# A change to a kernel

A Trainium2 kernel in Tile for eight cores. Each change is traced through the code before it is run; then its result is given, and at the end why.

## The inputs

From the reference program:

~~~python
kernel_name = 'mk_macaron_d1_jaxref_r2_a18db4'
~~~

The reference program's inputs, by name, type and shape, before any split over the cores:

~~~text
L0_attn_x: bfloat16 [8, 1024, 512]
L0_attn_Wq: bfloat16 [256, 512]
L0_attn_Wk: bfloat16 [256, 512]
L0_attn_Wv: bfloat16 [512, 512]
L0_attn_Wog: bfloat16 [512, 512]
L0_attn_Wi: bfloat16 [8, 512]
L0_attn_bi: bfloat16 [8]
L0_attn_Wf: bfloat16 [8, 512]
L0_attn_bf: bfloat16 [8]
L0_attn_ln_w: bfloat16 [512]
L0_attn_ln_b: bfloat16 [512]
L0_attn_Wout: bfloat16 [512, 512]
L0_ffn_U1: bfloat16 [512, 128]
L0_ffn_V1: bfloat16 [128, 2048]
L0_ffn_b1: bfloat16 [2048]
L0_ffn_U2: bfloat16 [2048, 128]
L0_ffn_V2: bfloat16 [128, 512]
L0_ffn_b2: bfloat16 [512]
~~~

## The kernel

This version passes the check below. Parts that the changes do not touch are left out, as marked.

~~~python
import numpy as np
import ml_dtypes
from concourse import bass, mybir
from concourse.libnrt import (
    PhysicalAddress,
    get_dma_mask_from_physical,
    logical_to_physical_core_id,
)
A = mybir.ActivationFunctionType
O = mybir.AluOpType
F32 = mybir.dt.float32
BF = mybir.dt.bfloat16
RING = ("core_a", "core_b", "hbm")
T = 1024
D = 512
NB = 2
TB = T // NB
NH = 8
CH = 128
GELU = A.Gelu_apprx_tanh
# ... lines 21 to 30 left out
def build(tc, ins, outs, comm=True):
    nc = tc.nc
    V, S, G, PE, SP = nc.vector, nc.scalar, nc.gpsimd, nc.tensor, nc.sync
    pid = nc.sync.partition_id() if comm else None
    out = outs[0]
    x = ins["L0_attn_x"]
    ident_np = np.eye(128, dtype=ml_dtypes.bfloat16)
    cf = np.zeros((128, 384), np.float32)
    cf[:, 0:128] = np.eye(128)
    cf[:, 128:256] = 15.0 * np.triu(np.ones((128, 128)))
    cf[:, 256:384] = 15.0
    bm = np.zeros((128, 4, 65), ml_dtypes.bfloat16)
    for j in range(4):
        bm[32 * j : 32 * j + 32, j] = 1
    ident_d = nc.inline_tensor(ident_np, name="c_ident")
    cf_d = nc.inline_tensor(cf, name="c_cf")
    sel = np.zeros((24, 8), ml_dtypes.bfloat16)
    dl = np.zeros((24, 8, TB), ml_dtypes.bfloat16)
    for i in range(3):
        for h in range(8):
            sel[8 * i + h, h] = 1
            dl[8 * i + h, h] = 1
    sel_d = nc.inline_tensor(sel, name="c_sel")
    dl_d = nc.inline_tensor(dl.reshape(24, 8 * TB), name="c_dl")
    bm_d = nc.inline_tensor(bm.reshape(128, 260), name="c_bm")
    n_scr = nc.dram_tensor("n_scr", [NB, 24, TB], BF)
    g_scr = nc.dram_tensor("g_scr", [NB, 8, TB], F32)
    from contextlib import ExitStack
    with ExitStack() as es:
        sb = es.enter_context(tc.tile_pool(name="sb", bufs=1))
        ps = es.enter_context(tc.tile_pool(name="ps", bufs=1, space=bass.MemoryType.PSUM))
# ... lines 62 to 70 stand in the diff
        U1 = t([128, 4, 128], name="U1")
        V1 = t([128, 2048], name="V1")
        U2 = t([128, 16, 128], name="U2")
        V2 = t([128, D], name="V2")
        rowsA = t([16, 128], name="rowsA")
        rowsB = t([12, 128], name="rowsB")
        sels = t([24, 8], name="sels")
        cfs = t([128, 384], F32, name="cfs")
        bms = t([128, 260], name="bms")
        wA = t([128, D], name="wA")
        wB = t([128, D], name="wB")
# ... lines 82 to 97 stand in the diff
        SP.dma_start(out=wB[0:64], in_=ins["L0_attn_Wog"][:, :])
# ... lines 99 to 104 stand in the diff
        SP.dma_start(out=sels[:], in_=sel_d[:])
        SP.dma_start(out=bms[:], in_=bm_d[:])
        SP.dma_start(out=bG[:, 0:8], in_=ins["L0_attn_bi"].rearrange("(o a) -> o a", o=1).broadcast_to([128, 8]))
        SP.dma_start(out=bG[:, 8:16], in_=ins["L0_attn_bf"].rearrange("(o a) -> o a", o=1).broadcast_to([128, 8]))
        SP.dma_start(out=b2b[:], in_=ins["L0_ffn_b2"].rearrange("(o a) -> o a", o=1))
        idf, tri, on15 = cfs[:, 0:128], cfs[:, 128:256], cfs[:, 256:384]
        ones = t([128, 128], name="ones")
        V.memset(ones[:], 1.0)
        om = t([128, 128], name="om")
        V.memset(om[:], 1.0 / 512)
        warm = t([128, 1], name="warm")
        S.activation(warm[:], ones[:, 0:1], GELU)
        mhalf = t([128, 8], F32, name="mhalf")
# ... lines 118 to 163 stand in the diff
        def ffn_q(pT, n, name, res):
            q = ps.tile([128, n], F32, name="pQ", tag="Q", bufs=1)
            hts = []
            for fb in range(16):
                hp = pH([128, n])
                ht = t([128, n], name="h" + name, tag="h", bufs=6)
                PE.matmul(hp[:], lhsT=V1[:, fb * 128 : fb * 128 + 128], rhs=pT[:], start=True, stop=True)
                gelus.append(S.activation(ht[:], hp[:], GELU, bias=b1[:, fb : fb + 1]))
                hts.append(ht)
                if fb >= 2:
                    PE.matmul(q[:], lhsT=U2[:, fb - 2], rhs=hts[fb - 2][:], start=fb == 2, stop=False)
                yield
            for fb in (14, 15):
                PE.matmul(q[:], lhsT=U2[:, fb], rhs=hts[fb][:], start=False, stop=fb == 15)
            qT = t([128, n], name="qT" + name, tag="qT", bufs=2)
            V.tensor_scalar(qT[:], q[:], 0.5, None, O.mult)
# ... lines 180 to 193 stand in the diff
                for k in range(2):
                    for c in range(4):
                        dbl = dp * 2 + k
                        PE.transpose(p[:, k, c * 128 : c * 128 + 128], xn_[b][:, c, dbl * 128 : dbl * 128 + 128], ident[:])
                if dp == 0:
# ... lines 199 to 206 stand in the diff
            qT = res[0]
            x1T = t([128, 4, TB], name=f"x1T{b}")
            for dbl in range(4):
                p = pH([128, TB])
                PE.matmul(p[:], lhsT=V2[:, dbl * 128 : dbl * 128 + 128], rhs=qT[:], start=True, stop=True)
# ... lines 212 to 218 stand in the diff
        u1m = t([128, 128], name="u1m")
        V.tensor_copy(u1m[:], p[:])
        U1c = t([128, 4, 128], name="U1c")
        V.tensor_tensor(U1c[:], U1[:], u1m[:].unsqueeze(1).broadcast_to([128, 4, 128]), O.subtract)
        b1 = t([128, 16], F32, name="b1")
# ... lines 224 to 229 stand in the diff
        wall = t([128, 8, 1024], name="wall", tag="big0")
        wv4 = wall[:].rearrange("p r (d c) -> p d r c", d=4)
        mineW = t([128, 1024], name="mineW")
        wpk = t([128, 8192], name="wpk", tag="big2")
        def wview(o, n):
            return wpk[:, o : o + 4 * n].rearrange("p (d c) -> p d c", d=4)
        wk, wq = wview(0, 256), wview(1024, 256)
        wog, wo, wv = wview(2048, 512), wview(4096, 512), wview(6144, 512)
        wgT = t([128, 4, 16], name="wgT")
        b2bh = t([1, D], name="b2bh")
        def center(w, n, scale_rows):
            st = t([128, 6], F32, name="cst", bufs=3)
            mv = t([128, 2], F32, name="cmv", bufs=3)
            V.bn_stats(st[0:n], w[0:n])
            V.bn_aggr(mv[0:n], st[0:n])
            V.tensor_scalar(w[0:n], w[0:n], mv[0:n, 0:1], None, O.subtract)
            for (a, b, s) in scale_rows:
                V.tensor_scalar(w[a:b], w[a:b], s, None, O.mult)
        center(wA, 128, [(0, 32, 32.0**-0.5)])
        center(wB, 64, [])
        V.tensor_scalar(wB[64:128], wB[64:128], 0.5, None, O.mult)
        for half in range(2):
            p = pX([128, 2, 256], BF)
            for k in range(2):
                dbl = half * 2 + k
                PE.transpose(p[:, k, 0:128], wA[:, dbl * 128 : dbl * 128 + 128], ident[:])
                PE.transpose(p[:, k, 128:256], wB[:, dbl * 128 : dbl * 128 + 128], ident[:])
            V.tensor_copy(mineW[:, half * 512 : half * 512 + 512].rearrange("p (a b) -> p a b", a=2), p[:])
        if comm:
            with tc.collective(replica_groups=[list(range(8))], shared_outs=[wall[:]], sems=1) as cc:
                cc.remote_dma_broadcast_einops(wall[:], mineW[:], remote_sem=cc.sems[0], repeat="R p f -> S p R f")
                cc.wait_inc(cc.sems[0], 16, acquire=[wall[:]])
        else:
            for r in range(8):
                SP.dma_start(out=wall[:, r], in_=mineW[:])
        def prep2():
            for b in range(NB):
                SP.dma_start(out=RB[b][0:24], in_=dl_d[:].rearrange("p (a b) -> p a b", a=8))
            for h in range(8):
                G.memset(qpad[:, h], 0.0)
            center(wG, 16, [])
            p = pX([128, 4, 16], BF)
            for dbl in range(4):
                PE.transpose(p[:, dbl], wG[0:16, dbl * 128 : dbl * 128 + 128], ident[0:16, 0:16])
            V.tensor_copy(wgT[:], p[:])
            G.tensor_scalar(b2bh[:], b2b[:], 0.5, None, O.mult)
            yield
            for dst, a, n in ((wk, 32, 32), (wq, 0, 32), (wv, 64, 64), (wog, 128, 64), (wo, 192, 64)):
                for dbl in range(4):
                    E = V if n == 32 or dbl % 2 == 0 else G
                    E.tensor_copy(dst[:, dbl].rearrange("p (r c) -> p r c", c=n), wv4[:, dbl, :, a : a + n])
                yield
        qpad = t([128, 8, T], name="qpad", tag="big1")
        vx = t([128, 8, 8, 65], name="vx", tag="big3")
        G.memset(vx[:, :, :, 64:65], 1.0)
        kT = t([128, 2, T], name="kT")
        qT_ = t([128, 2, T], name="qT_")
# ... lines 287 to 294 stand in the diff
        G.memset(LB[:], 1.0)
        RB = [t([27, 8, TB], name=f"RB{b}") for b in range(NB)]
        DT = t([128, 8, 8, 128], name="DT", tag="big0")
        gb = {}
# ... lines 299 to 329 stand in the diff
            V.scalar_tensor_tensor(a_[:], th[:, cs, 0:8], 15.0, Fs[:], O.mult, O.subtract)
            yield
            aS = t([128, 4, 3, 8], name="aS", bufs=2)
            ar = t([128, 4, 8], F32, name="ar", bufs=2)
            V.tensor_copy(aS[:, :, 0], a_[:])
            V.tensor_tensor(aS[:, :, 1], a_[:], aS[:, :, 0], O.subtract)
            V.tensor_tensor(ar[:], a_[:], aS[:, :, 0], O.subtract)
            V.tensor_tensor(aS[:, :, 2], ar[:], aS[:, :, 1], O.subtract)
            pa = pX([24, 4, 128], BF)
            for c in range(4):
                PE.transpose(pa[:, c], aS[:, c].rearrange("p a b -> p (a b)"), ident[:])
            tok = slice(b * TB, b * TB + TB)
            V.tensor_copy(LB[0:24, tok], pa[:].rearrange("p a b -> p (a b)"))
            pm = pX([8, TB])
            PE.matmul(pm[:], lhsT=sels[:], rhs=LB[0:24, tok], start=True, stop=True)
            m0 = 1 + b * TB
            V.tensor_tensor_scan(
                MT[:, m0 : m0 + TB],
                z8[:].broadcast_to([8, TB]),
                pm[:],
                MT[:, m0 - 1 : m0],
                O.add,
                O.max,
            )
            gd = t([8, 4, 128], F32, name="gd", bufs=2)
            mpv = MT[:, b * TB : b * TB + TB].rearrange("p (a b) -> p a b", b=128)[:, :, 0:1].broadcast_to([8, 4, 128])
            V.tensor_tensor(gd[:], mpv, MT[:, m0 : m0 + TB].rearrange("p (a b) -> p a b", b=128), O.subtract)
            gds[b] = gd
            yield
            pmn = pX([128, 4, 8])
            for c in range(4):
                PE.matmul(pmn[:, c], lhsT=MT[:, m0 + c * 128 : m0 + c * 128 + 128], rhs=idf[0:8, 0:8], start=True, stop=True)
            nS = t([128, 4, 3, 8], name="nS", bufs=2)
            nr = t([128, 4, 8], F32, name="nr", bufs=2)
            V.tensor_scalar(nS[:, :, 0], pmn[:], -1.0, None, O.mult)
            V.scalar_tensor_tensor(nr[:], pmn[:], -1.0, nS[:, :, 0], O.mult, O.subtract)
            V.tensor_copy(nS[:, :, 1], nr[:])
            V.tensor_tensor(nS[:, :, 2], nr[:], nS[:, :, 1], O.subtract)
            pn = pX([24, 4, 128], BF)
            for c in range(4):
                PE.transpose(pn[:, c], nS[:, c].rearrange("p a b -> p (a b)"), ident[:])
            nT = t([24, TB], name="nT", bufs=2)
            V.tensor_copy(nT[:], pn[:].rearrange("p a b -> p (a b)"))
            for i in range(3):
                SP.dma_start(out=RB[b][24 + i : 25 + i], in_=nT[8 * i : 8 * i + 8, :])
            V.tensor_tensor(mt[:, cs], pmn[:], Fs[:], O.add)
            yield
        def attn_exp(b, pX):
            cs = slice(b * 4, b * 4 + 4)
            gd = gds[b]
            exps.append(S.activation(gd[:], gd[:], A.Exp))
            SP.dma_start(out=g_scr[b], in_=gd[:].rearrange("p a b -> p (a b)"))
            g_bc = t([128, 2, TB], F32, name=f"gbc{b}", tag="gbc", bufs=2)
            for gi in range(2):
                for j in range(4):
                    SP.dma_start(
                        out=g_bc[32 * j : 32 * j + 32, gi],
                        in_=g_scr[b, 4 * gi + j : 4 * gi + j + 1].broadcast_to([32, TB]),
                    )
            gb[b] = g_bc
            exps.append(S.activation(emt[:, cs], mt[:, cs], A.Exp, scale=-1.0))
            for c in range(4):
                ci = b * 4 + c
                for gi in range(2):
                    p = pX([128, 4, 128])
                    PE.matmul(
                        p[:],
                        lhsT=LB[:, ci * 128 : ci * 128 + 128],
                        rhs=RB[b][:, 4 * gi : 4 * gi + 4, c * 128 : c * 128 + 128],
                        start=True,
                        stop=True,
                    )
                    exps.append(S.activation(DT[:, ci, 4 * gi : 4 * gi + 4], p[:], A.Exp))
                G.affine_select(DT[:, ci], DT[:, ci], [[0, 8], [1, 128]], O.is_ge, 0.0, base=0, channel_multiplier=-1)
                yield
        def attn_proj(b, pX):
            xh = xhs[b]
            ts_ = slice(b * TB, b * TB + TB)
            for w, dst in ((wk, kT), (wq, qT_)):
                for gi in range(2):
                    p = pX([128, TB])
                    for dbl in range(4):
                        PE.matmul(p[:], lhsT=w[:, dbl, gi * 128 : gi * 128 + 128], rhs=xh[:, dbl], start=dbl == 0, stop=dbl == 3)
                    S.activation(dst[:, gi, ts_], p[:], A.Copy)
                    yield
            for j in range(4):
                SP.dma_start(
                    out=qpad[32 * j : 32 * j + 32, j::4, ts_],
                    in_=qT_[32 * j : 32 * j + 32, :, ts_],
                )
            for c in range(4):
                p = pX([128, 8, 64])
                for dbl in range(4):
                    PE.matmul(p[:], lhsT=xh[:, dbl, c * 128 : c * 128 + 128], rhs=wv[:, dbl], start=dbl == 0, stop=dbl == 3)
                S.activation(vx[:, b * 4 + c, :, 0:64], p[:], A.Copy)
                yield
            SW = t([128, 4, TB], name=f"SW{b}", tag="SW", bufs=2)
            SB = t([128, 4, TB], name=f"SB{b}", tag="SB", bufs=2)
            for vb in range(4):
                p = pX([128, TB])
                for dbl in range(4):
                    PE.matmul(p[:], lhsT=wog[:, dbl, vb * 128 : vb * 128 + 128], rhs=xh[:, dbl], start=dbl == 0, stop=dbl == 3)
                og = t([128, TB], name="og", bufs=2)
                S.activation(og[:], p[:], A.Tanh, scale=0.5)
                G.tensor_scalar(SW[:, vb], og[:], 1.0, lnw[:, vb : vb + 1], O.add, O.mult)
                G.tensor_scalar(SB[:, vb], og[:], 1.0, lnb[:, vb : vb + 1], O.add, O.mult)
                yield
            SWB[b] = (SW, SB)
        Cs = t([128, 2, 260], F32, name="Cs")
        hTb = {}
        state = {}
        def chunk_a(ci):
            b, c = divmod(ci, 4)
# ... lines 443 to 448 stand in the diff
                    PE.transpose(kp[:, gi], kT[:, gi, tsl], ident[:])
                kt = t([128, 8, 32], name="kt", bufs=2)
                V.tensor_tensor(
                    kt[:],
                    kp[:].rearrange("p a (b c) -> p (a b) c", c=32),
                    DT[:, ci, :, 127:128].broadcast_to([128, 8, 32]),
                    O.mult,
                )
            if ci > 0:
                qg = t([128, 2, 128], name="qg", bufs=2)
                G.tensor_tensor(qg[:], qT_[:, :, tsl], gb[b][:, :, bsl], O.mult)
                state["qg", ci] = qg
# ... lines 461 to 467 stand in the diff
                for gi in range(2):
                    u = pX([128, 260])
                    PE.matmul(
                        u[:],
                        lhsT=kt[:, 4 * gi : 4 * gi + 4],
                        rhs=vx[:, ci, 4 * gi : 4 * gi + 4],
                        start=True,
                        stop=True,
                    )
                    if ci == 0:
                        V.tensor_copy(Cs[:, gi], u[:])
                    else:
                        gam = gb[b][:, gi, c * 128 + 127 : c * 128 + 128]
                        V.scalar_tensor_tensor(Cs[:, gi], Cs[:, gi], gam, u[:], O.mult, O.add)
                G.tensor_tensor(Cb[:], Cs[:], bms[:].unsqueeze(1).broadcast_to([128, 2, 260]), O.mult)
                state["Cb", ci] = Cb
        def chunk_b(ci):
            pt = state["pt", ci]
            hh = t([128, 2, 4, 64], name="hh", bufs=2)
            state["hh", ci] = hh
            for gi in range(2):
                o = pX([128, 260])
                if ci > 0:
                    PE.matmul(o[:], lhsT=state["qg", ci][:, gi], rhs=state["Cb", ci - 1][:, gi], start=True, stop=False)
                for j in range(4):
                    h = 4 * gi + j
                    PE.matmul(o[:, j * 65 : j * 65 + 65], lhsT=pt[:, h], rhs=vx[:, ci, h], start=ci == 0, stop=ci == 0 or j == 3)
                ov = o[:].rearrange("p (j k) -> p j k", k=65)
                den = t([128, 4], F32, name="den", bufs=4)
                rd = t([128, 4], F32, name="rd", bufs=4)
                V.scalar_tensor_tensor(den[:], ov[:, :, 64], -1.0, emt[:, ci, 4 * gi : 4 * gi + 4], O.mult, O.max)
                V.tensor_tensor(den[:], ov[:, :, 64], den[:], O.max)
                V.tensor_scalar(den[:], den[:], 1e-6, None, O.add)
                V.reciprocal(rd[:], den[:])
                V.tensor_tensor(hh[:, gi], ov[:, :, 0:64], rd[:].unsqueeze(2).broadcast_to([128, 4, 64]), O.mult)
        def chunk_c(ci):
            b, c = divmod(ci, 4)
            bsl = slice(c * 128, c * 128 + 128)
            hf = state["hh", ci][:].rearrange("p a b c -> p (a b c)")
            st = t([128, 6], F32, name="sth", bufs=2)
            mv = t([128, 2], F32, name="mvh", bufs=2)
            V.bn_stats(st[:], hf)
# ... lines 510 to 519 stand in the diff
            if c == 0:
                hTb[b] = t([128, 4, TB], name=f"hT{b}", tag="xT", bufs=2)
            hT = hTb[b]
            SW, SB = SWB[b]
# ... lines 524 to 546 stand in the diff
            sl = slice(t0, t0 + n)
# ... lines 548 to 566 stand in the diff
                p = pH([128, D])
                PE.matmul(p[:], lhsT=qT[:, c * 128 : c * 128 + 128], rhs=V2[:], start=True, stop=False)
                for dbl in range(4):
                    PE.matmul(
                        p[:, dbl * 128 : dbl * 128 + 128],
                        lhsT=xT[:, dbl, c * 128 : c * 128 + 128],
                        rhs=ident[:],
                        start=False,
                        stop=False,
                    )
                PE.matmul(p[:], lhsT=ones[0:1, :], rhs=b2bh[0:1, :], start=False, stop=True)
                if len(mines) == 0 or mines[-1][1] == 2:
                    mines.append([t([128, 2, D], name=f"mine{len(mines)}", tag=("SW", "SB")[len(mines) % 2], bufs=2), 0])
                m = mines[-1]
                S.activation(m[0][:, m[1]], p[:], A.Copy)
                m[1] += 1
                yield
        def chain(*gs):
            for g in gs:
                yield from g
        def run(*gs):
            st_ = [[g, 0, float(n)] for g, n in gs]
            while st_:
                e = min(st_, key=lambda e: e[1] / e[2])
                try:
                    next(e[0])
# ... lines 593 to 617 stand in the diff
                tc.collective(replica_groups=[list(range(8))], shared_outs=[e[:] for e in evs], sems=4)
                if comm
                else None
            )
            cc = cc_ctx.__enter__() if comm else None
            def ship(i):
                if not comm:
                    return
                for arm in tc.SwitchCoreId([mybir.EngineType.Pool], n=256):
                    base = arm.logical - arm.logical % 8
                    rank = arm.logical % 8
                    root = logical_to_physical_core_id(base, arm.node_id_4, trn_type="TRN2")
                    if rank != 0:
                        pa = PhysicalAddress.from_phys(root)
                        mask = get_dma_mask_from_physical(arm.pa.phys, root)
                        cc.remote_dma(
                            evs[i][:, rank - 1, :],
                            mines[i][0][:].rearrange("p a b -> p (a b)"),
                            remote_sem=cc.sems[i],
                            pid=pa.pnc,
                            routing_id=pa.rid,
                            dma_engine_mask=mask,
                        )
                    else:
                        if i == 0:
                            cc.wait_entry_barrier(synchronizes=[e[:] for e in evs])
                        tot = 0
                        for r in range(1, 8):
                            src = logical_to_physical_core_id(base + r, arm.node_id_4, trn_type="TRN2")
                            tot += bin(get_dma_mask_from_physical(src, arm.pa.phys)).count("1")
# ... lines 648 to 660 stand in the diff
        for g in gelus[n_g1:]:
            tc.add_manual_dep(g.ins, exps[-1].ins.name, NOSYNC, reason="activation tables")
        if comm:
            cc_ctx.__exit__(None, None, None)
        def store(i, r, src):
            o_ = out[r, i * 256 : i * 256 + 256, :].rearrange("(w p) d -> p w d", p=128)
            SP.dma_start(out=o_, in_=src)
        if comm:
            with tc.If(pid == 0):
                for i in range(4):
                    store(i, 0, mines[i][0][:])
                    for r in range(1, 8):
                        store(i, r, evs[i][:, r - 1, :].rearrange("p (a b) -> p a b", a=2))
        else:
            for i in range(4):
                store(i, 0, mines[i][0][:])
def kernel(tc, ins, outs):
    build(tc, ins, outs)
~~~

## The check

Each version is built for the chip and then run in the instruction-level simulator with its race detector on. The run must end, and the outputs must be finite and agree with the reference within bounds. A version can fail by a data race, a semaphore race, a deadlock, NaN or inf, wrong values, a read of memory that it has not written, or a refusal by the build. The simulator fills memory that was never written with NaN and refuses most reads of bytes that still belong to an earlier tile. Tile gives a tile its slot at its first write; tiles of one tag take their slots in the order in which the code first writes them, while other ready work may be reordered; a deadlock over slots is found when the kernel is built.

## Change 1, to the kernel above

~~~diff
--- before.py
+++ after.py
@@ -62,9 +62,11 @@
         def t(shape, dt=BF, name=None, tag=None, bufs=1):
             return sb.tile(shape, dt, name=name, tag=tag or name, bufs=bufs)
         def pH(shape, dt=F32):
-            return ps.tile(shape, dt, name="pH", tag="H", bufs=3)
+            return ps.tile(shape, dt, name="pH", tag="H", bufs=2)
         def pX(shape, dt=F32):
-            return ps.tile(shape, dt, name="pX", tag="X", bufs=4)
+            return ps.tile(shape, dt, name="pX", tag="X", bufs=3)
+        def pG(shape, dt=F32):
+            return ps.tile(shape, dt, name="pG", tag="G", bufs=2)
         xn_ = [t([128, 4, D], name=f"xnat{i}", tag="xx", bufs=2) for i in range(NB)]
         xv = x[0].rearrange("(c p) d -> p c d", p=128)
         ident = t([128, 128], name="ident")
@@ -82,16 +84,13 @@
         wG = t([16, D], name="wG")
         bG = t([128, 16], name="bG")
         b2b = t([1, D], name="b2b")
+        S.dma_start(out=ident[:], in_=ident_d[:])
         SP.dma_start(out=xn_[0][:, 0:2], in_=xv[:, 0:2])
-        S.dma_start(out=ident[:], in_=ident_d[:])
         SP.dma_start(out=xn_[0][:, 2:4], in_=xv[:, 2:4])
-        S.dma_start(out=rowsA[:], in_=ins["L0_ffn_b1"].rearrange("(a b) -> a b", b=128))
         S.dma_start(out=U1[:], in_=ins["L0_ffn_U1"].rearrange("(c p) r -> p c r", p=128))
         SP.dma_start(out=V1[:], in_=ins["L0_ffn_V1"][:, :])
+        S.dma_start(out=rowsA[:], in_=ins["L0_ffn_b1"].rearrange("(a b) -> a b", b=128))
         SP.dma_start(out=U2[:], in_=ins["L0_ffn_U2"].rearrange("(c p) r -> p c r", p=128))
-        S.dma_start(out=rowsB[0:4], in_=ins["L0_ffn_b2"].rearrange("(a b) -> a b", b=128))
-        S.dma_start(out=rowsB[4:8], in_=ins["L0_attn_ln_w"].rearrange("(a b) -> a b", b=128))
-        S.dma_start(out=rowsB[8:12], in_=ins["L0_attn_ln_b"].rearrange("(a b) -> a b", b=128))
         SP.dma_start(out=wA[0:32], in_=ins["L0_attn_Wq"][:, :])
         SP.dma_start(out=wA[32:64], in_=ins["L0_attn_Wk"][:, :])
         SP.dma_start(out=wA[64:128], in_=ins["L0_attn_Wv"][:, :])
@@ -99,6 +98,9 @@
         SP.dma_start(out=wB[64:128], in_=ins["L0_attn_Wout"][:, :])
         SP.dma_start(out=V2[:], in_=ins["L0_ffn_V2"][:, :])
         SP.dma_start(out=xn_[1][:], in_=xv[:, 4:8])
+        SP.dma_start(out=rowsB[0:4], in_=ins["L0_ffn_b2"].rearrange("(a b) -> a b", b=128))
+        SP.dma_start(out=rowsB[4:8], in_=ins["L0_attn_ln_w"].rearrange("(a b) -> a b", b=128))
+        SP.dma_start(out=rowsB[8:12], in_=ins["L0_attn_ln_b"].rearrange("(a b) -> a b", b=128))
         SP.dma_start(out=wG[0:8], in_=ins["L0_attn_Wi"][:, :])
         SP.dma_start(out=wG[8:16], in_=ins["L0_attn_Wf"][:, :])
         SP.dma_start(out=cfs[:], in_=cf_d[:])
@@ -118,46 +120,52 @@
         G.memset(mhalf[:], -0.5)
         z8 = t([8, 1], F32, name="z8")
         G.memset(z8[:], 0.0)
-        def rstd_bcast(pP, var, n, eps, name):
-            ve = t([128, n], F32, name="ve" + name, tag="ve", bufs=2)
-            rs = t([128, n], name="rs" + name, tag="rs", bufs=2)
-            G.tensor_scalar(ve[:], var, eps, None, O.add)
-            G.tensor_tensor(rs[:], ve[:], mhalf[:, 0:n], O.pow)
+        def rstd_of(ve, n, name, dt=BF):
+            rs = t([128, n], dt, name="rs" + name, tag="rs" + ("f" if dt == F32 else ""), bufs=2)
+            G.tensor_tensor(rs[:], ve, mhalf[:, 0:n], O.pow)
+            return rs
+        def rstd_bcast(pP, rs, n, name):
             p = pP([128, n, 128])
             for c in range(n):
                 PE.matmul(p[:, c], lhsT=rs[:, c : c + 1].broadcast_to([128, 128]), rhs=ident[:], start=True, stop=True)
             bc = t([128, n * 128], name="bc" + name, tag="bc", bufs=2)
             S.activation(bc[:], p[:].rearrange("p a b -> p (a b)"), A.Copy)
             return bc
-        def stats_T(pP, xT, n, name):
+        def stats_T(pP, xT, n, name, act=False):
             sq = t([128, 4, n * 128], name="sq" + name, tag="sq", bufs=1)
-            G.tensor_tensor(sq[:, 0:1], xT[:, 0:1], xT[:, 0:1], O.mult)
-            for dbl in range(1, 4):
-                V.tensor_tensor(sq[:, dbl], xT[:, dbl], xT[:, dbl], O.mult)
-            p = pP([128, n, 2])
-            for c in range(n):
-                for i, src in enumerate((xT, sq)):
+            for dbl in range(4):
+                if dbl == 0:
+                    G.tensor_tensor(sq[:, dbl], xT[:, dbl], xT[:, dbl], O.mult)
+                elif act and dbl < 3:
+                    S.activation(sq[:, dbl], xT[:, dbl], A.Square)
+                else:
+                    V.tensor_tensor(sq[:, dbl], xT[:, dbl], xT[:, dbl], O.mult)
+            p = pP([128, 2, n])
+            for i, src in enumerate((xT, sq)):
+                for c in range(n):
                     for dbl in range(4):
                         PE.matmul(
-                            p[:, c, i : i + 1],
+                            p[:, i, c : c + 1],
                             lhsT=src[:, dbl, c * 128 : c * 128 + 128],
                             rhs=om[:, 0:1],
                             start=dbl == 0,
                             stop=dbl == 3,
                         )
-            mm = t([128, n, 2], F32, name="mm" + name, tag="mm", bufs=2)
-            V.tensor_copy(mm[:], p[:])
+            mm = t([128, n], F32, name="mm" + name, tag="mm", bufs=2)
+            V.tensor_copy(mm[:], p[:, 0])
             m2 = t([128, n], F32, name="m2" + name, tag="m2", bufs=2)
-            V.tensor_tensor(m2[:], mm[:, :, 0], mm[:, :, 0], O.mult)
-            var = t([128, n], F32, name="var" + name, tag="var", bufs=2)
-            V.tensor_tensor(var[:], mm[:, :, 1], m2[:], O.subtract)
-            return var
+            V.scalar_tensor_tensor(m2[:], mm[:], -1.0, mm[:], O.mult, O.mult)
+            ve = t([128, n], F32, name="ve" + name, tag="ve", bufs=2)
+            V.scalar_tensor_tensor(ve[:], p[:, 1], 1e-5, m2[:], O.add, O.add)
+            return ve
         gelus = []
         exps = []
-        def ffn_p(pP, xT, bc, n, name):
+        def ffn_p(pP, xT, n):
             p = pP([128, n])
             for dbl in range(4):
                 PE.matmul(p[:], lhsT=U1c[:, dbl], rhs=xT[:, dbl], start=dbl == 0, stop=dbl == 3)
+            return p
+        def ffn_n(p, bc, n, name):
             pT = t([128, n], name="pT" + name, tag="pT", bufs=2)
             V.tensor_tensor(pT[:], p[:], bc[:], O.mult)
             return pT
@@ -180,14 +188,15 @@
             res.append(qT)
             yield
         x1 = {}
-        def ffn1_pre(b, pH=pH):
+        def ffn1_load(b, pH):
             var = t([128, 4], F32, name=f"v1_{b}", tag="var1", bufs=2)
             for c in range(4):
                 st = t([128, 6], F32, name="st1", bufs=3)
                 mv = t([128, 2], F32, name="mv1", bufs=4)
                 V.bn_stats(st[:], xn_[b][:, c])
                 V.bn_aggr(mv[:], st[:])
-                V.tensor_copy(var[:, c : c + 1], mv[:, 1:2])
+                V.tensor_scalar(var[:, c : c + 1], mv[:, 1:2], 1e-5, None, O.add)
+            rs = rstd_of(var[:], 4, f"f1{b}")
             xT = t([128, 4, TB], name=f"xT{b}", tag="xT", bufs=2)
             for dp in range(2):
                 p = pH([128, 2, TB], BF)
@@ -199,8 +208,11 @@
                     S.activation(xT[:, 0:2], p[:], A.Copy)
                 else:
                     V.tensor_copy(xT[:, 2:4], p[:])
-            bc = rstd_bcast(pH, var[:], 4, 1e-5, f"f1{b}")
-            return xT, bc
+            return xT, rs
+        def ffn1_p(b, xT, rs, pH):
+            p = ffn_p(pH, xT, TB)
+            bc = rstd_bcast(pH, rs, 4, f"f1{b}")
+            return ffn_n(p, bc, TB, f"f1{b}")
         def ffn1(b, xT, pT, pH):
             res = []
             yield from ffn_q(pT, TB, f"f1{b}", res)
@@ -212,7 +224,10 @@
                 V.scalar_tensor_tensor(x1T[:, dbl], p[:], b2h[:, dbl : dbl + 1], xT[:, dbl], O.add, O.add)
                 yield
             x1[b] = x1T
-        f1 = [ffn1_pre(0)]
+        wps = pH([128, 512])
+        for _ in range(6):
+            PE.matmul(wps[:], lhsT=ones[:], rhs=ones[:, 0:1].broadcast_to([128, 512]), start=True, stop=True)
+        xT0, rs0 = ffn1_load(0, pH)
         p = pX([128, 128])
         for dbl in range(4):
             PE.matmul(p[:], lhsT=om[:], rhs=U1[:, dbl], start=dbl == 0, stop=dbl == 3)
@@ -224,6 +239,7 @@
         p = pX([128, 16], BF)
         PE.transpose(p[:], rowsA[:], ident[0:16, 0:16])
         V.tensor_copy(b1[:], p[:])
+        pT0 = ffn1_p(0, xT0, rs0, pH)
         cols = t([128, 12], F32, name="cols")
         lnw, lnb = cols[:, 4:8], cols[:, 8:12]
         b2h = t([128, 4], F32, name="b2h")
@@ -287,8 +303,7 @@
         MT = t([8, 1 + T], F32, name="MT")
         G.memset(MT[:, 0:1], 0.0)
         th = t([128, 8, 16], F32, name="th")
-        pre = t([128, 9, 8], F32, name="pre")
-        G.memset(pre[:, 0], 0.0)
+        pre = t([128, 8], F32, name="pre")
         mt = t([128, 8, 8], F32, name="mt")
         emt = t([128, 8, 8], F32, name="emt")
         LB = t([27, T], name="LB")
@@ -299,31 +314,43 @@
         gds = {}
         SWB = {}
         xhs = {}
-        def attn_pre(b, pX):
+        def attn_pre(b, pX, pS):
             x1T = x1[b]
-            var = stats_T(pX, x1T, 4, f"a{b}")
-            yield
-            bc = rstd_bcast(pX, var[:], 4, 1e-5, f"a{b}")
-            yield
+            ve = stats_T(pS, x1T, 4, f"a{b}")
+            rsf = rstd_of(ve[:], 4, f"a{b}", F32)
+            p = pS([128, 4, 16])
+            for c in range(4):
+                for dbl in range(4):
+                    PE.matmul(p[:, c], lhsT=x1T[:, dbl, c * 128 : c * 128 + 128], rhs=wgT[:, dbl], start=dbl == 0, stop=dbl == 3)
+            gp = t([128, 4, 16], F32, name="gp", bufs=2)
+            V.tensor_tensor(gp[:], p[:], rsf[:].unsqueeze(2).broadcast_to([128, 4, 16]), O.mult)
+            V.tensor_tensor(gp[:], gp[:], bG[:].unsqueeze(1).broadcast_to([128, 4, 16]), O.add)
+            cs = slice(b * 4, b * 4 + 4)
+            S.activation(th[:, cs], gp[:], A.Tanh, scale=1.0 / 15)
+            rs = t([128, 4], name=f"rsb{b}", tag="rsb", bufs=2)
+            V.tensor_copy(rs[:], rsf[:])
+            bc = rstd_bcast(pS, rs, 4, f"a{b}")
             xh = t([128, 4, TB], name=f"xh{b}", tag="xT", bufs=2)
             for dbl in range(4):
                 V.tensor_tensor(xh[:, dbl], x1T[:, dbl], bc[:], O.mult)
             xhs[b] = xh
             yield
-            p = pX([128, 4, 16])
-            for c in range(4):
-                for dbl in range(4):
-                    PE.matmul(p[:, c], lhsT=xh[:, dbl, c * 128 : c * 128 + 128], rhs=wgT[:, dbl], start=dbl == 0, stop=dbl == 3)
-            gp = t([128, 4, 16], F32, name="gp", bufs=2)
-            V.tensor_tensor(gp[:], p[:], bG[:].unsqueeze(1).broadcast_to([128, 4, 16]), O.add)
-            cs = slice(b * 4, b * 4 + 4)
-            S.activation(th[:, cs], gp[:], A.Tanh, scale=1.0 / 15)
-            yield
-            for c in range(b * 4, b * 4 + 4):
-                G.tensor_tensor(pre[:, c + 1], pre[:, c], th[:, c, 8:16], O.add)
             pf = pX([128, 4, 8])
             PE.matmul(pf[:], lhsT=tri, rhs=th[:, cs, 8:16], start=True, stop=False)
-            PE.matmul(pf[:], lhsT=on15, rhs=pre[:, cs], start=False, stop=True)
+            if b > 0:
+                PE.matmul(pf[:], lhsT=on15, rhs=pre[:].unsqueeze(1).broadcast_to([128, 4, 8]), start=False, stop=False)
+            for c in range(3):
+                PE.matmul(
+                    pf[:, c + 1 : 4],
+                    lhsT=on15,
+                    rhs=th[:, b * 4 + c, 8:16].unsqueeze(1).broadcast_to([128, 3 - c, 8]),
+                    start=False,
+                    stop=c == 2,
+                )
+            if b == 0:
+                G.tensor_tensor(pre[:], th[:, 0, 8:16], th[:, 1, 8:16], O.add)
+                G.tensor_tensor(pre[:], pre[:], th[:, 2, 8:16], O.add)
+                G.tensor_tensor(pre[:], pre[:], th[:, 3, 8:16], O.add)
             Fs = t([128, 4, 8], F32, name="Fs", bufs=2)
             V.tensor_copy(Fs[:], pf[:])
             a_ = t([128, 4, 8], F32, name="a_", bufs=2)
@@ -443,6 +470,7 @@
             tsl = slice(ci * 128, ci * 128 + 128)
             bsl = slice(c * 128, c * 128 + 128)
             pt = t([128, 8, 128], name="pt", bufs=2)
+            sS = t([128, 8, 128], name="sS", bufs=2)
             if ci < 7:
                 kp = pX([128, 2, 128], BF)
                 for gi in range(2):
@@ -461,7 +489,8 @@
             for gi in range(2):
                 sp = pX([128, 4, 128])
                 PE.matmul(sp[:], lhsT=kT[:, gi, tsl], rhs=qpad[:, 4 * gi : 4 * gi + 4, tsl], start=True, stop=True)
-                V.tensor_tensor(pt[:, 4 * gi : 4 * gi + 4], sp[:], DT[:, ci, 4 * gi : 4 * gi + 4], O.mult)
+                S.activation(sS[:, 4 * gi : 4 * gi + 4], sp[:], A.Copy)
+                V.tensor_tensor(pt[:, 4 * gi : 4 * gi + 4], sS[:, 4 * gi : 4 * gi + 4], DT[:, ci, 4 * gi : 4 * gi + 4], O.mult)
             state["pt", ci] = pt
             if ci < 7:
                 Cb = t([128, 2, 260], name="Cb", bufs=2)
@@ -510,10 +539,12 @@
             V.bn_aggr(mv[:], st[:])
             rs = t([128, 1], F32, name="rsh", bufs=2)
             ve = t([128, 1], F32, name="veh", bufs=2)
-            G.tensor_scalar(ve[:], mv[:, 1:2], 1e-6, None, O.add)
+            nb = t([128, 1], F32, name="nbh", bufs=2)
+            V.tensor_scalar(ve[:], mv[:, 1:2], 1e-6, None, O.add)
             G.tensor_tensor(rs[:], ve[:], mhalf[:, 0:1], O.pow)
+            V.scalar_tensor_tensor(nb[:], mv[:, 0:1], -1.0, rs[:], O.mult, O.mult)
             hn = t([128, 512], name="hn", bufs=2)
-            V.tensor_scalar(hn[:], hf, mv[:, 0:1], rs[:, 0:1], O.subtract, O.mult)
+            S.activation(hn[:], hf, A.Identity, bias=nb[:], scale=rs[:])
             hp = pX([128, 4, 128], BF)
             for vb in range(4):
                 PE.transpose(hp[:, vb], hn[:, vb * 128 : vb * 128 + 128], ident[:])
@@ -524,23 +555,22 @@
             hm = t([128, 4, 128], name="hm", bufs=2)
             V.tensor_tensor(hm[:], hp[:], SW[:, :, bsl], O.mult)
             G.tensor_tensor(hT[:, :, bsl], hm[:], SB[:, :, bsl], O.add)
-        def attn_chunks(lo, hi):
-            for i in range(lo, hi):
-                if i == lo:
-                    chunk_a(i)
-                    yield
-                if i + 1 < hi:
+        def attn_chunks():
+            chunk_a(0)
+            yield
+            for i in range(8):
+                if i + 1 < 8:
                     chunk_a(i + 1)
                     yield
                 chunk_b(i)
                 yield
-                if i > lo:
+                if i > 0:
                     chunk_c(i - 1)
-                yield
-            chunk_c(hi - 1)
-            yield
+                yield i - 1
+            chunk_c(7)
+            yield 7
         x2 = {}
-        def attn_out(b, t0, n):
+        def attn_out(b, t0, n, pX):
             if b not in x2:
                 x2[b] = t([128, 4, TB], name=f"x2T{b}", tag="xx", bufs=2)
             x2T = x2[b]
@@ -548,19 +578,22 @@
             for db_ in range(4):
                 p = pX([128, n])
                 for vb in range(4):
-                    PE.matmul(p[:], lhsT=wo[:, vb, db_ * 128 : db_ * 128 + 128], rhs=hTb[b][:, vb, sl], start=vb == 0, stop=vb == 3)
-                V.tensor_tensor(x2T[:, db_, sl], p[:], x1[b][:, db_, sl], O.add)
+                    PE.matmul(p[:], lhsT=wo[:, vb, db_ * 128 : db_ * 128 + 128], rhs=hTb[b][:, vb, sl], start=vb == 0, stop=False)
+                PE.matmul(p[:], lhsT=ident[:], rhs=x1[b][:, db_, sl], start=False, stop=True)
+                S.activation(x2T[:, db_, sl], p[:], A.Copy)
                 yield
         mines = []
-        def ffn2(b, t0, n):
+        def ffn2(b, t0, n, pS):
             nt = n // 128
             nm = f"f2{b}{t0}"
             xT = x2[b][:, :, t0 : t0 + n]
-            var = stats_T(pH, xT, nt, nm)
-            bc = rstd_bcast(pH, var[:], nt, 1e-5, nm)
+            ve = stats_T(pS, xT, nt, nm, True)
+            rs = rstd_of(ve[:], nt, nm)
+            p = ffn_p(pS, xT, n)
+            bc = rstd_bcast(pS, rs, nt, nm)
+            pT = ffn_n(p, bc, n, nm)
             yield
             res = []
-            pT = ffn_p(pH, xT, bc, n, nm)
             yield from ffn_q(pT, n, nm, res)
             qT = res[0]
             for c in range(nt):
@@ -593,25 +626,21 @@
                     e[1] += 1
                 except StopIteration:
                     st_.remove(e)
-        pT0 = ffn_p(pH, f1[0][0], f1[0][1], TB, "f10")
-        f1.append(ffn1_pre(1, pX))
-        pT1 = ffn_p(pX, f1[1][0], f1[1][1], TB, "f11")
         p = pX([128, 12], BF)
         PE.transpose(p[:], rowsB[:], ident[0:12, 0:12])
         V.tensor_copy(cols[:], p[:])
         V.tensor_scalar(b2h[:], cols[:, 0:4], 0.5, None, O.mult)
-        run((ffn1(0, f1[0][0], pT0, pX), 1))
+        xT1, rs1 = ffn1_load(1, pX)
+        pT1 = ffn1_p(1, xT1, rs1, pX)
+        run((ffn1(0, xT0, pT0, pX), 1))
         run((prep2(), 1))
-        run((attn_pre(0, pX), 1))
-        run((ffn1(1, f1[1][0], pT1, pH), 1))
+        run((attn_pre(0, pG, pG), 1))
+        run((ffn1(1, xT1, pT1, pH), 1))
         n_g1 = len(gelus)
-        run((attn_pre(1, pH), 1))
-        run((attn_exp(0, pX), 1))
+        run((attn_pre(1, pG, pH), 1))
+        run((attn_exp(0, pG), 1))
         run((attn_proj(0, pX), 1))
-        run((attn_chunks(0, 4), 1))
-        run((attn_exp(1, pH), 1))
-        run((attn_proj(1, pH), 1))
-        run((attn_out(0, 0, TB), 1))
+        run((attn_exp(1, pG), 1))
         evs = [t([128, 7, 2 * D], name=f"ev{i}", tag=f"big{(0,1,2,3)[i]}") for i in range(4)]
         def ships():
             cc_ctx = (
@@ -648,13 +677,24 @@
                         cc.wait_inc(cc.sems[i], tot, acquire=[evs[i][:]])
             return cc_ctx, ship
         cc_ctx, ship = ships()
-        run((chain(attn_chunks(4, 6), attn_out(1, 0, 256), attn_chunks(6, 8), attn_out(1, 256, 256)), 26))
-        run((ffn2(0, 0, TB), 23))
+        ac = attn_chunks()
+        def upto(n):
+            while next(ac) != n:
+                pass
+        upto(2)
+        run((attn_proj(1, pH), 1))
+        upto(3)
+        run((attn_out(0, 0, TB, pH), 1))
+        upto(5)
+        run((attn_out(1, 0, 256, pG), 1))
+        upto(7)
+        run((attn_out(1, 256, 256, pG), 1))
+        run((ffn2(0, 0, TB, pH), 23))
         ship(0)
         ship(1)
-        run((ffn2(1, 0, 256), 1))
+        run((ffn2(1, 0, 256, pG), 1))
         ship(2)
-        run((ffn2(1, 256, 256), 1))
+        run((ffn2(1, 256, 256, pG), 1))
         ship(3)
         for e in exps:
             tc.add_manual_dep(e.ins, gelus[n_g1 - 1].ins.name, NOSYNC, reason="activation tables")
~~~

### Trace

1. The diff, hunk by hunk.
 - PSUM tags: `H` goes 3→2, `X` 4→3, new `G` with 2; `Q` stays 1.
 - Loads: `ident`, `rowsA` and `rowsB` change place, `rowsB` also changes queue.
 - `rstd_of`, `rstd_bcast`, `stats_T`, `ffn_p`, `ffn_n`: the statistics are split up. `stats_T` uses PSUM `[128, 2, n]`, and epsilon is folded into `ve`.
 - `ffn1_pre` becomes `ffn1_load` and `ffn1_p`. Six warm-up matmuls go into `wps`.
 - `attn_pre`: gates are computed from `x1T`. `pre` shrinks to `[128, 8]`, and prefix sums run on the PE.
 - `chunk_a`: a new `sS` (bufs 2) between the scores and `pt`.
 - `chunk_c`: normalisation moves to an ACT Identity with `nb`.
 - `attn_chunks`: one generator over chunks 0 to 7 that yields chunk numbers.
 - `attn_out`: the residual is added by an identity matmul. `ffn2` takes a pool argument.
 - Driver: `ac`, `upto(n)`, and a new place for `attn_proj(1, pH)`.

2. PSUM budget. Before: 3 + 4 + 1 = 8 slots. After: 2 + 3 + 2 + 1 = 8. The largest shapes, `[128, 512]` F32 and `[128, 2, 512]` BF, are 2048 bytes each, one bank, and the Trainium skill gives 8 banks per partition. It fits.

3. Can two slots starve a caller? `ffn1_p` holds `p = ffn_p(pH, xT, TB)` while `rstd_bcast(pH, ...)` takes a second `H` tile. The ACT copy to `bc` frees the second, and `ffn_n` frees the first. Two live tiles, two slots. `ffn2` does the same with `pS`. In `attn_pre(0, pG, pG)` the `stats_T` tile is fully read into `mm` and `ve` before the gate tile and the broadcast tile are needed. `wps` is written by six matmuls and has no reader, so it holds its slot only until they end. No cycle here.

4. Accumulation in `stats_T`. Each column `p[:, i, c : c + 1]` has its own start at `dbl == 0` and stop at 3, and the columns run one after another. A later start clears the bank's written bits, but the Trainium skill's PSUM page says that bits are cleared and not data, so finished columns keep their sums. In `pf` the only start covers all of `[128, 4, 8]`. The later matmuls then add: c = 0 to columns 1..3, c = 1 to 2..3, c = 2 to 3. Chunk 3 receives the sums of chunks 0, 1 and 2. For b = 1, `pre` holds the sum of chunks 0 to 3, written in `attn_pre(0)`. The arithmetic agrees with the old prefix.

5. Operand legality. `V.scalar_tensor_tensor(ve[:], p[:, 1], 1e-5, m2[:], ...)` has one PSUM tensor. `m2` is minus the squared mean, so `ve` is variance plus epsilon. The GpSimd power reads `ve` and `mhalf`, both SBUF. In `chunk_c`, `bias=nb[:], scale=rs[:]` are F32 `[128, 1]`, with `nb = -mean * rs`: the same value as before. Scaling the gate product by `rsf` per token equals scaling `x1T` first. These hold.

6. Moved reads early on. `rowsB` is read by the driver's transpose after its three loads are issued. `b1` is built before the first GELU is traced. `wgT` is written in `prep2()`, which precedes `attn_pre(0, ...)`. All have writers earlier in the trace.

7. Growth of SBUF: `sS` is 2 × 2048 bytes per partition and the rest is small. The total cannot be formed, because the full allocation list is not usable with the omitted lines.

8. The new driver order. The order is `attn_pre(1)`, `attn_exp(0, pG)`, `attn_proj(0, pX)`, `attn_exp(1, pG)`, then `upto(2)`, then `attn_proj(1, pH)`. Which chunks does `upto(2)` trace? By hand:
 - Before the loop: `chunk_a(0)`, yields None.
 - i = 0: `chunk_a(1)`, `chunk_b(0)`, yields -1.
 - i = 1: `chunk_a(2)`, `chunk_b(1)`, `chunk_c(0)`, yields 0.
 - i = 2: `chunk_a(3)`, `chunk_b(2)`, `chunk_c(1)`, yields 1.
 - i = 3: `if i + 1 < 8` holds, so `chunk_a(4)`; then `chunk_b(3)`, `chunk_c(2)`, and `yield i - 1` gives 2. Here `upto(2)` stops.
 So `chunk_a(4)` is traced before `attn_proj(1, pH)`.

9. What does `chunk_a(4)` read? `b, c = divmod(4, 4)` gives b = 1, c = 0, and `tsl = slice(512, 640)`. It runs `PE.transpose(kp[:, gi], kT[:, gi, tsl], ident[:])`, then `qT_[:, :, tsl]`, then `lhsT=kT[:, gi, tsl]`, then `rhs=vx[:, ci, ...]` with ci = 4.

10. Who writes those bytes? `S.activation(dst[:, gi, ts_], p[:], A.Copy)` in `attn_proj`, with `ts_ = slice(b * TB, b * TB + TB)`. For b = 0 that is tokens 0..511. Tokens 512..1023 are written only for b = 1, which is traced after `upto(2)`. Is there an earlier fill? `kT = t([128, 2, T], name="kT")` and `qT_` have their own tags with one buffer and no memset in the printed lines. `qpad` is zeroed by `prep2`, so its columns would be stale zeros. `vx[:, 4, :, 0:64]` has no writer either; only its column 64 is set to 1.0.

11. Could scheduling repair the order? Dependencies follow the trace: `chunk_a(4)`'s read has no earlier writer for tokens 512..639, so the later `attn_proj(1)` write becomes a write-after-read that waits for it. Reordering cannot put the write first. The old driver traced `attn_proj(1, pH)` before `attn_chunks(4, 6)`, and its `attn_chunks(0, 4)` stopped the lookahead at `i + 1 < hi`. The new lookahead has no such bound.

12. Does an earlier build failure pre-empt this? Tag `xT` is written in the order `xT0, xT1, xh0, xh1, hT0, hT1` over two slots. `hT0` is first written in `chunk_c(0)` and needs `xh0`, whose last reads are in `attn_proj(0)`, already traced. `hT1` comes at `chunk_c(4)`, after `attn_proj(1)` has read `xh1`. `gb[1]` and `DT[:, 4]` exist, from `attn_exp(1)`. For tag `Cb`, `chunk_a(i + 1)` writes the third tile while `chunk_b(i)` still has to read `Cb(i-1)`; that read needs nothing that depends on the third tile, so it can go ahead. No cycle shows.

13. Later calls. `upto(3)` runs `chunk_c(3)` before `attn_out(0, 0, TB, pH)`. `upto(5)` finishes `chunk_c(5)` before `attn_out(1, 0, 256, pG)`. `upto(7)` ends on the last yield. Only the boundary at chunk 4 is misplaced.

14. Weighing. The fault is certain on every schedule: the matmul with `lhsT=kT[:, gi, 512:640]` in `chunk_a(4)` reads bytes never written. The expected failure is a read of never-written memory, with NaN as its possible visible form.

Verdict before the run: it reads memory that it has not written, or goes out of bounds (chance of passing: 3 in 100).

### Result

The version was refused by the build.

~~~text
ValueError: Not enough space for pool "sb" with 210.78125 kb per partition, max_allocated=0 in MemoryType.SB. There was 207.8740234375 kb per partition left
Pool allocated at kernel.py:60
~~~

## Trying a fix

The message says that pool "sb" needs 210.78125 kb per partition and has 207.8740234375 kb, so 2.907 kb too much. The line that set it off is `sS = t([128, 8, 128], name="sS", bufs=2)`: 8 × 128 bf16 elements are 2048 bytes, and two buffers are 4 kb. The shrunken `pre` gives back only about 0.25 kb. One buffer fewer for `sS` would free 2 kb, too little. The repair must free at least 2.907 kb. `pt` has the shape and dtype of `sS`, so the ACT copy can land in `pt` and the product with `DT` can run in place, which keeps the ACT evacuation. Steps 8 to 11 hold as a second fault behind this one: `upto(2)` traces `chunk_a(4)` before `attn_proj(1, pH)`. `upto(1)` stops after `chunk_a(3)`.

~~~diff
--- before.py
+++ after.py
@@ -471,5 +471,4 @@
             bsl = slice(c * 128, c * 128 + 128)
             pt = t([128, 8, 128], name="pt", bufs=2)
-            sS = t([128, 8, 128], name="sS", bufs=2)
             if ci < 7:
                 kp = pX([128, 2, 128], BF)
@@ -490,6 +489,6 @@
                 sp = pX([128, 4, 128])
                 PE.matmul(sp[:], lhsT=kT[:, gi, tsl], rhs=qpad[:, 4 * gi : 4 * gi + 4, tsl], start=True, stop=True)
-                S.activation(sS[:, 4 * gi : 4 * gi + 4], sp[:], A.Copy)
-                V.tensor_tensor(pt[:, 4 * gi : 4 * gi + 4], sS[:, 4 * gi : 4 * gi + 4], DT[:, ci, 4 * gi : 4 * gi + 4], O.mult)
+                S.activation(pt[:, 4 * gi : 4 * gi + 4], sp[:], A.Copy)
+                V.tensor_tensor(pt[:, 4 * gi : 4 * gi + 4], pt[:, 4 * gi : 4 * gi + 4], DT[:, ci, 4 * gi : 4 * gi + 4], O.mult)
             state["pt", ci] = pt
             if ci < 7:
@@ -682,5 +681,5 @@
             while next(ac) != n:
                 pass
-        upto(2)
+        upto(1)
         run((attn_proj(1, pH), 1))
         upto(3)
~~~

Without `sS` the pool needs 206.78125 kb, about 1.09 kb below the limit. The in-place product reads and writes the same elements, and `pt` keeps two buffers whose earlier reader, `chunk_b(i - 1)`, is traced before `chunk_a(i + 1)` writes. With `upto(1)` every read of tokens 512 and up follows its writer. `attn_proj(1, pH)` now comes before `chunk_c(2)`, and tag `xT` keeps its order. The remaining risk is the smaller PSUM tags and the omitted lines. Chance of passing: 85 in 100.

The patched version passed the check.

The pass confirms that the pool fits without `sS` and that the new order runs; the patched version was not run on a chip. The patch cures the refusal. It gives up the separate staging buffer: the ACT copy now needs a free `pt` slot. `attn_proj(1, pH)` moves one loop pass earlier. No run tested `upto(1)` alone, so the second fault rests on the trace.

## Why change 1 failed

The rule is space per partition: each tag of pool `sb` takes `bufs` times its largest tile, rounded up to 32 bytes, and the sum must fit before any program exists. The kernel before the change needed 211872 bytes, which left 991 bytes of the limit unused. The change adds 3968 bytes net, 4096 of them for `sS`.

The second fault has its own rule: Tile orders conflicting accesses as the code traces them, so a write must be traced before its read. The bound `i + 1 < hi` protected that before.

On a chip. The build refuses this version, so no program exists and nothing reaches a chip.

The trace in hindsight. Step 7 went wrong: "The total cannot be formed, because the full allocation list is not usable with the omitted lines." No addition was tried. The tiles standing in the kernel and the diff sum to 215840 bytes. The SBUF page of the Trainium skill gives about 208 KiB usable, 212992 bytes, so the sum already failed against that.

Step 12 asked whether an earlier build failure pre-empts the read and tested only slot cycles, not space. Step 14 then ranked the unwritten read first. Step 6 has a smaller slip: it sets `b1` before the first GELU traced, but `S.activation(warm[:], ones[:, 0:1], GELU)` comes earlier. That call takes no `bias=b1`, so nothing turns on it.

Steps 8 to 11 hold on the printed code. That fault never showed in a run, since the build refused this version. The patched version does not have it: with `upto(1)`, `chunk_a(3)` is the last chunk traced ahead of `attn_proj(1, pH)`.

To carry over. When a change adds or enlarges tiles in a pool holding nearly all of SBUF, add up every tag in bytes (largest tile, rounded to 32, times `bufs`) before tracing order. A refusal over space comes before any fault in the run.
